# A change to a kernel

A Trainium2 kernel in raw Bass. Each change is traced through the code before it is run; then its result is given, and at the end why.

## The inputs

From the reference program:

~~~python
kernel_name = 'mk_vit_tower_cls_d2_tok_img2048_r4_3a06da'
~~~

The reference program's inputs, by name, type and shape:

~~~text
x: float32 [32, 64, 64, 2]
cls_tok: float32 [1, 1, 512]
L0_tok_A: float32 [64, 64, 64, 2]
L0_tok_B: float32 [64, 64, 2]
L0_tok_log_dt: float32 [64, 1]
L0_attn_norm_w: float32 [512]
L0_attn_in_proj_w: float32 [2048, 512]
L0_attn_conv_w: float32 [1024, 1, 4]
L0_attn_conv_b: float32 [1024]
L0_attn_x_proj_w: float32 [33, 1024]
L0_attn_dt_w: float32 [1024, 1]
L0_attn_dt_b: float32 [1024]
L0_attn_A_log: float32 [1024, 16]
L0_attn_D_param: float32 [1024]
L0_attn_out_proj_w: float32 [512, 1024]
L0_ffn_router_w: float32 [32, 512]
L0_ffn_gate_w: float32 [32, 192, 512]
L0_ffn_up_w: float32 [32, 192, 512]
L0_ffn_down_w: float32 [32, 512, 192]
L1_attn_W_qkv: float32 [1536, 512]
L1_attn_W_o: float32 [512, 512]
L1_ffn_weight: float32 [512, 512]
L1_ffn_bias: float32 [512]
~~~

## The kernel

This version passes the check below. Parts that the changes do not touch are left out, as marked.

~~~python
from contextlib import ExitStack
import concourse.bass as bass
from concourse import mybir
F32 = mybir.dt.float32
ALU = mybir.AluOpType
ACT = mybir.ActivationFunctionType
AX = mybir.AxisListType
P = 128
HEADS = 64
NS = 64
BATCH = 32
TOK = HEADS + 1
T = BATCH * TOK
D = 512
FT = D // P
def ssm_kernels(nc, hT, ident, A_rows, A_cols, B_in, C_in, log_dt, cls_tok, slots_d, after):
# ... lines 17 to 20 left out
    with ExitStack() as ctx:
        def sb(name, shape):
            return ctx.enter_context(nc.sbuf_tensor(name, shape, F32))
        def sem(name):
            return ctx.enter_context(nc.semaphore(name))
# ... lines 26 to 46 left out
        zero = sb("a_zero", [P, 4, D])
        bank = [ctx.enter_context(nc.psum_tensor(f"a_bank{i}", [P, 512], F32)) for i in range(8)]
# ... lines 49 to 100 left out
        def _(act):
            act.wait_ge(small_in, 48)
            act.activation(dth[:, :], dth[:, :], ACT.Exp).then_inc(dt_ready, 1)
            def group(g):
                with act.Fori(0, NIT) as it:
                    for u in range(4):
                        act.wait_ge(x_done, (g * NIT + it) * 4 + u + 1)
                        act.activation(U[:, 4 * u:4 * u + 4, 0:P], bank[4 + u % 2][:, :].rearrange("p (h n) -> p h n", h=4),
                                       ACT.Copy).then_inc(x_ready, 1)
                for s in range(STEPS):
                    m = 1 << s
                    for q in range(UQ):
                        act.wait_ge(uv_done, g * (UQ * STEPS) + s * UQ + q + 1)
                        got = bank[q % 4][:, :].rearrange("p (h n) -> p h n", h=2)
                        act.activation(U[:, 2 * q:2 * q + 2, 0:P], got[:, :, 0:P], ACT.Copy).then_inc(u_ready, 1)
                        act.activation(U[:, 2 * q:2 * q + 2, P + m:P + 2 * m], got[:, :, P:P + m],
                                       ACT.Copy).then_inc(u_ready, 1)
                hv = hT[:, :, :].rearrange("p j (c t) -> p j c t", t=TOK)
                for f in range(4):
                    act.wait_ge(k_done, g * 4 + f + 1)
                    act.activation(hv[:, :, :, bass.ds(g * GH + (1 + 4 * f), 4)],
                                   bank[f][:, :].rearrange("p (h j c) -> p j c h", h=4, j=FT), ACT.Copy).then_inc(k_ready, 1)
# ... lines 123 to 126 left out
        def _(pe):
            pe.wait_ge(setup, 5)
            def turn_sums(g):
                pe.wait_ge(prep, g * PREP + 6)
                pe.transpose(bank[6][0:2 * GH, 0:P], rs[:, :], ident[:, :]).then_inc(norms_t, 1)
# ... lines 132 to 200 left out
        def _(dve):
            dve.memset(signs[:, :], -1.0).then_inc(setup, 1)
            dve.memset(ones[:, :], 1.0).then_inc(setup, 1)
            dve.tensor_scalar(two_i[:, :], ident[:, :], 2.0, None, ALU.mult).then_inc(setup, 1)
# ... lines 205 to 216 left out
            hv = hT[:, :, :].rearrange("p j (c t) -> p j c t", t=TOK)
# ... lines 218 to 223 left out
            def prepare(g, step):
# ... lines 225 to 233 left out
                elif step == 2:
                    dve.wait_ge(prep, base + 1)
                    dve.tensor_tensor(AT[:, :, :], AT[:, :, :], heads(ident[:, :]), ALU.add).then_inc(prep, 1)
                elif step == 3:
                    dve.wait_ge(prep, base + 2)
                    dve.tensor_tensor(rawU[:, :, :], rawU[:, :, :], heads(ident[:, :]), ALU.add).then_inc(prep, 1)
                elif step == 4:
                    dve.wait_ge(prep, base + 4)
                    dve.tensor_reduce(rs[:, 0:GH], AT[:, :, :], AX.X, ALU.add, apply_absolute_value=True).then_inc(prep, 1)
                elif step == 5:
                    dve.tensor_reduce(rs[:, GH:2 * GH], rawU[:, :, :], AX.X, ALU.add, apply_absolute_value=True).then_inc(prep, 1)
                elif step == 6:
                    dve.wait_ge(norms_t, 2 * g + 1)
                    dve.tensor_reduce(m32[:, :], bank[6][0:2 * GH, 0:P], AX.X, ALU.max).then_inc(prep, 1)
                    dve.wait_ge(prep, base + 7)
                    dve.tensor_scalar(dg[:, :], ident[0:2 * GH, 0:2 * GH], m32[:, 0:1], None, ALU.mult).then_inc(prep, 1)
# ... lines 250 to 256 left out
            def group(g, last=False):
# ... lines 258 to 281 left out
                for M in (U, V):
                    dve.scalar_tensor_tensor(out=M[:, :, 0:P], in0=M[:, :, 0:P], scalar=2.0, in1=heads(ident[:, :]),
                                             op0=ALU.mult, op1=ALU.subtract).then_inc(g_ready, 1)
                for s in range(STEPS - 1):
                    for q in range(UQ):
                        dve.wait_ge(uv_done, g * (UQ * STEPS) + s * UQ + q + 1)
                        got = bank[4 + q % 4][:, :].rearrange("p (h n) -> p h n", h=2)
                        if s == 0:
                            dve.tensor_tensor(L[:, 2 * q:2 * q + 2, 0, :], got[:, :, P:P + BATCH],
                                              V[:, 2 * q:2 * q + 2, P:P + BATCH], ALU.add).then_inc(v_ready, 1)
# ... lines 292 to 307 left out
GB = 4
GT = GB * TOK
NG = BATCH // GB
DI = 2 * D
# ... lines 312 to 314 left out
KC = 4
EPS = 1e-5
MB = 2
MT = MB * TOK
# ... lines 319 to 326 left out
class MambaWeights:
    def __init__(self, nc, ctx):
        def sb(name, shape):
            return ctx.enter_context(nc.sbuf_tensor("m_" + name, shape, F32))
        self.w_in = sb("w_in", [P, FT, 2 * DI])
        self.w_out = sb("w_out", [P, ET, D])
# ... lines 333 to 338 left out
        self.Dp = sb("D", [P, ET])
        self.norm_w = sb("norm_w", [P, FT])
        self.loaded = ctx.enter_context(nc.semaphore("m_weights"))
# ... lines 342 to 347 left out
def mamba(nc, hT, ident, mean_w, xs_d, w):
# ... lines 349 to 352 left out
    with ExitStack() as ctx:
        def sb(name, shape):
            return ctx.enter_context(nc.sbuf_tensor("m_" + name, shape, F32))
        def sem(name):
            return ctx.enter_context(nc.semaphore("m_" + name))
        w_in, w_out, w_x, conv_w, conv_b = w.w_in, w.w_out, w.w_x, w.conv_w, w.conv_b
        dt_w, dt_b, A, Dp, norm_w, weights = w.dt_w, w.dt_b, w.A, w.Dp, w.norm_w, w.loaded
# ... lines 360 to 366 left out
        scale = sb("scale", [P, 2, MT])
        eps = sb("eps", [P, 2])
# ... lines 369 to 380 left out
        py = [ctx.enter_context(nc.psum_tensor(f"m_py{i}", [P, 512], F32)) for i in range(2)]
# ... lines 382 to 396 left out
        def images(ap):
            return ap.rearrange("p (b t) -> p b t", t=TOK)
# ... lines 399 to 418 left out
        def _(pe):
            def mean(q, bank):
                for k in range(FT):
                    mm = pe.matmul(py[bank][:, MT:2 * MT], mean_w[:, :], hT[:, k, bass.ds(q * MT, MT)], start=(k == 0), stop=(k == FT - 1))
                mm.then_inc(mean_done, 1)
            def var(q, bank):
                pe.wait_ge(sq_ready, q + 1)
                for k in range(FT):
                    mm = pe.matmul(py[bank][:, MT:2 * MT], mean_w[:, :], sq[:, k, :], start=(k == 0), stop=(k == FT - 1))
# ... lines 428 to 470 left out
            def turn(g, b, first=False, last=False, more=True):
                for u in range(NU):
# ... lines 473 to 482 left out
                    for n in range(HN):
                        mm = pe.matmul(py[k % 2][:, 0:MT], ident[:, :], hs[u % NB][:, n, :],
# ... lines 485 to 500 left out
            pe.wait_ge(weights, 16 * 10)
# ... lines 502 to 524 left out
        def _(act):
            act.wait_ge(weights, 16 * 10)
# ... lines 527 to 532 left out
            def log_var(q, first=False):
# ... lines 534 to 537 left out
                act.activation(scale[:, 0, :], variance[:, :], ACT.Ln, bias=eps[:, 0:1]).then_inc(ln_ready, 1)
                act.activation(scale[:, 1, :], variance[:, :], ACT.Ln, bias=eps[:, 1:2], scale=1.0 + EPS).then_inc(ln_ready, 1)
            def root(q):
                act.wait_ge(ln_ready, q * 2 + 2)
                act.activation(scale[:, :, :], scale[:, :, :], ACT.Exp, scale=-0.5).then_inc(scale_ready, 1)
            def tap_piece(q, b, j):
                act.wait_ge(in_done, q * 2 * NP + j + 1)
                for at, e in enumerate(PIECES[j]):
                    act.activation(xc[b][:, e, :], pw[j][:, at * MT:(at + 1) * MT], ACT.Identity, bias=conv_b[:, e:e + 1],
                                   scale=conv_w[:, e, KC - 1:KC]).then_inc(tap0, 1)
# ... lines 548 to 555 left out
            def take_xs(q, first=False):
# ... lines 557 to 560 left out
                act.activation(xs[:, :], pw[0][0:XP, 0:MT], ACT.Copy).then_inc(xs_ready, 1)
            def steps(q, b, first=False):
                act.wait_ge(s_done, q + 1)
                for e in range(ET):
                    act.activation(dt[b][:, e, :], pw[1][:, 0:MT], ACT.Identity, bias=dt_b[:, e:e + 1],
                                   scale=dt_w[:, e:e + 1]).then_inc(x_ready, 1)
# ... lines 567 to 571 left out
                act.activation(ex[:, :, :], ex[:, :, :], ACT.Exp, scale=-1.0).then_inc(ln_steps, 1)
# ... lines 573 to 577 left out
            def turn(g, b, first=False, last=False, more=True):
                act.wait_ge(dt_ready, g + 1)
                for u in range(NU):
# ... lines 581 to 585 left out
                    for n in range(HN):
                        at = k * ST + half * HN + n
                        act.activation(images(dA[u % NB][:, n, :])[:, :, 1:TOK], images(dt[b][:, k, :])[:, :, 1:TOK],
                                       ACT.Exp, scale=A[:, at:at + 1]).then_inc(dA_ready, 1)
# ... lines 590 to 605 left out
            for k in range(FT // 2, FT):
                act.activation(w_in[:, k, :], w_in[:, k, :], ACT.Identity, scale=norm_w[:, k:k + 1]).then_inc(scaled, 1)
# ... lines 608 to 625 left out
        def _(pool):
# ... lines 627 to 631 left out
            def residual(q, step):
                if step == 0:
                    pool.wait_ge(scale_ready, q + 1)
                    pool.tensor_tensor(sq[:, :, :], dev[:, :, :], scale[:, 0, :].unsqueeze(1).broadcast_to([P, FT, MT]),
                                       ALU.mult).then_inc(n_ready, 1)
                else:
                    here = hT[:, :, bass.ds(q * MT, MT)]
                    pool.wait_ge(n_ready, q + 1)
                    pool.tensor_tensor(here, here, sq[:, :, :], ALU.add).then_inc(n_added, 1)
            def log_step(q, b, step):
# ... lines 642 to 647 left out
                elif step == 2:
                    pool.wait_ge(log_steps, q * 3 + 2)
                    pool.tensor_tensor(lp[:, :, :], lp[:, :, :], e1[:, :, :], ALU.add).then_inc(log_steps, 1)
                else:
                    pool.wait_ge(log_steps, q * 3 + 3)
                    pool.tensor_tensor(dt[b][:, :, :], dt[b][:, :, :], lp[:, :, :], ALU.add).then_inc(dt_ready, 1)
# ... lines 654 to 678 left out
        def _(dve):
            dve.sem_inc(h_ready, 4)
            dve.memset(eps[:, 0:1], EPS).then_inc(zeros_set, 1)
            dve.memset(eps[:, 1:2], EPS * EPS).then_inc(zeros_set, 1)
            for i in range(NB):
                dve.memset(dA[i][:, :, :].rearrange("p n (b t) -> p n b t", t=TOK)[:, :, :, 0], 0.0).then_inc(zeros_set, 1)
# ... lines 685 to 696 left out
            def scale_x(q, b):
                dve.wait_ge(scale_ready, q + 1)
                dve.tensor_tensor(xg[b][:, :, :], dev[:, :, :], scale[:, 1, :].unsqueeze(1).broadcast_to([P, FT, MT]),
                                  ALU.mult).then_inc(xg_ready, 1)
            def conv_piece(q, b, j):
# ... lines 702 to 704 left out
                for s in range(1, KC):
                    for at, e in enumerate(PIECES[j]):
                        to = images(xc[b][:, e, :])[:, :, s:TOK]
                        if s > 1:
                            dve.wait_ge(taps, done + n * (s - 2) + at + 1)
                        dve.scalar_tensor_tensor(out=to, in0=images(pw[j][:, at * MT:(at + 1) * MT])[:, :, 0:TOK - s],
                                                 scalar=conv_w[:, e, KC - 1 - s:KC - s], in1=to,
                                                 op0=ALU.mult, op1=ALU.add).then_inc(conv_ready if s == KC - 1 else taps, 1)
# ... lines 713 to 724 left out
            def add_tiles(g, part):
# ... lines 726 to 730 left out
                dve.tensor_tensor(here, here, pw[2 - 2 * part][:, 0:n * MT].rearrange("p (j t) -> p j t", t=MT), ALU.add).then_inc(h_ready, 1)
            def turn(g, b, first=False, last=False, more=True):
                for u in range(NU):
# ... lines 734 to 750 left out
                    dve.tensor_tensor_scan(hs[u % NB][:, :, :].rearrange("p n t -> p (n t)"),
                                           dA[u % NB][:, :, :].rearrange("p n t -> p (n t)"), bu, 0.0,
                                           ALU.mult, ALU.add).then_inc(scanned, 1)
# ... lines 754 to 767 left out
            dve.wait_ge(weights, 16 * 10)
# ... lines 769 to 778 left out
            for k in range(ET):
                dve.tensor_scalar(skip[:, k, :], ident[:, :], Dp[:, k:k + 1], None, ALU.mult).then_inc(skip_set, 1)
# ... lines 781 to 795 left out
I = 192
TT = 104
NT = T // TT
CT = 4 * TT
# ... lines 800 to 804 left out
def route(nc, hT, ident, mean_w, router_d, tri_d, iota_e_d, iota_j_d, first_d, x_tok, weight, slot, tile_end, tile_slot, tile_need, pairs):
    with ExitStack() as ctx:
        def sb(name, shape, dt=F32):
            return ctx.enter_context(nc.sbuf_tensor("r_" + name, shape, dt))
        def pb(name):
            return ctx.enter_context(nc.psum_tensor("r_" + name, [P, 512], F32))
        def sem(name):
            return ctx.enter_context(nc.semaphore("r_" + name))
# ... lines 813 to 817 left out
        first = sb("first", [P, E, NT])
        eps = sb("eps", [P, 1])
        xl = [sb(f"xl{i}", [P, FT, CT]) for i in range(2)]
# ... lines 821 to 824 left out
        which = sb("which", [TT, NT, 8], mybir.dt.uint32)
# ... lines 826 to 845 left out
        lg_done, lg_ready, tr_done, tr_ready, eps_set = map(sem, ("lg_done", "lg_ready", "tr_done", "tr_ready", "eps_set"))
# ... lines 847 to 854 left out
        def _(pe):
            pe.wait_ge(loaded, 16 * 5)
            def mean(c):
                for k in range(FT):
                    mm = pe.matmul(bm[:, 0:CT], mean_w[:, :], hT[:, k, bass.ds(c * CT, CT)], start=(k == 0), stop=(k == FT - 1))
                mm.then_inc(mean_done, 1)
            def chunk(c, b, more=True):
                pe.wait_ge(sq_ready, c + 1)
                for k in range(FT):
                    mm = pe.matmul(bv[:, 0:CT], mean_w[:, :], sq[:, k, :], start=(k == 0), stop=(k == FT - 1))
# ... lines 865 to 869 left out
                for q in range(4):
                    for k in range(FT):
                        mm = pe.matmul(bl[0:TT, q * E:(q + 1) * E], xl[b][:, k, q * TT:(q + 1) * TT], router[:, k, :],
                                       start=(k == 0), stop=(k == FT - 1))
                mm.then_inc(lg_done, 1)
                for q in range(4):
                    pe.wait_ge(tr_ready, c * 4 + q + 1)
                    for k in range(FT):
                        mm = pe.transpose(bt[q][0:TT, k * P:(k + 1) * P], xl[b][:, k, q * TT:(q + 1) * TT], ident[:, :])
# ... lines 879 to 893 left out
        def _(act):
            act.sem_inc(tr_ready, 4)
            act.wait_ge(eps_set, 2)
            def square(c, b):
                act.wait_ge(dev_ready, c + 1)
                act.activation(sq[:, :, :], xl[b][:, :, :], ACT.Square).then_inc(sq_ready, 1)
            def chunk(c, b, more=True):
                act.wait_ge(var_done, c + 1)
                act.activation(rstd[:, :], bv[:, 0:CT], ACT.Sqrt, bias=eps[:, 0:1]).then_inc(sd_ready, 1)
                if more:
                    square(c + 1, 1 - b)
                for q in range(4):
                    act.wait_ge(tr_done, c * 4 + q + 1)
                    act.activation(x_tok[:, bass.ds(c * 4 + q, 1), :], bt[q][0:TT, :].unsqueeze(1), ACT.Copy).then_inc(tr_ready, 1)
# ... lines 908 to 915 left out
        def _(dve):
            dve.sem_inc(lg_ready, 1)
            dve.memset(eps[:, :], EPS).then_inc(eps_set, 1)
            dve.memset(ones[:, :], 1.0).then_inc(eps_set, 1)
            def deviations(c, b, first=False):
# ... lines 921 to 923 left out
                dve.tensor_tensor(xl[b][:, :, :], hT[:, :, bass.ds(c * CT, CT)], bm[:, 0:CT].unsqueeze(1).broadcast_to([P, FT, CT]),
                                  ALU.subtract).then_inc(dev_ready, 1)
            def chunk(c, b, more=True):
# ... lines 927 to 929 left out
                dve.tensor_tensor(xl[b][:, :, :], xl[b][:, :, :], rstd[:, :].unsqueeze(1).broadcast_to([P, FT, CT]),
# ... lines 931 to 957 left out
            dve.tensor_reduce(chosen[:, :, :], hot[:, :, :, :].rearrange("p n k e -> p n e k"), AX.X, ALU.add).then_inc(step, 1)
            dve.wait_ge(exp_ready, 1)
            dve.tensor_reduce(wsum[:, :], weight[:, :, :], AX.X, ALU.add).then_inc(step, 1)
# ... lines 961 to 970 left out
            dve.tensor_tensor_scan(upto[:, :, :].rearrange("p e n -> p (e n)"), first[:, :, :].rearrange("p e n -> p (e n)"),
                                   total[:, :, :].rearrange("p e n -> p (e n)"), 0.0, ALU.mult, ALU.add).then_inc(step, 1)
            dve.wait_ge(step, 9)
            dve.tensor_scalar(tiles[:, :], upto[:, :, NT - 1], 1.0 / P, (P - 1) / P - 0.5 + 0.5 / P, ALU.mult, ALU.add).then_inc(step, 1)
            dve.wait_ge(step, 10)
            dve.tensor_scalar(tiles[:, :], tiles[:, :], ROUND, -ROUND, ALU.add, ALU.add).then_inc(step, 1)
# ... lines 977 to 979 left out
            dve.tensor_tensor_scan(ends[:, :], first[:, 0, 1:2].broadcast_to([P, E]), tiles[:, :], 0.0, ALU.mult, ALU.add).then_inc(step, 1)
# ... lines 981 to 987 left out
            dve.tensor_tensor(offs[:, :, :], upto[0:TT, :, :], base[0:TT, :].unsqueeze(2).broadcast_to([TT, E, NT]), ALU.add).then_inc(step, 1)
            dve.wait_ge(step, 18)
            for half in range(2):
                n = slice(half * (NT // 2), (half + 1) * (NT // 2))
                dve.tensor_tensor(pos[:, n, :], offs[:, :, n].rearrange("p e n -> p n e"),
                                  bt[half][0:TT, 0:HALF].rearrange("p (n e) -> p n e", e=E), ALU.add).then_inc(step, 1)
# ... lines 994 to 997 left out
            dve.tensor_reduce(slotf[:, :, :], hot[:, :, :, :], AX.X, ALU.add).then_inc(step, 1)
# ... lines 999 to 1003 left out
            dve.tensor_reduce(te[:, :], cmp[:, :, :], AX.X, ALU.add).then_inc(step, 1)
# ... lines 1005 to 1007 left out
            dve.tensor_scalar(tq[:, :], te[:, :], 1.0 / RING, -(RING - 1) / (2 * RING), ALU.mult, ALU.add).then_inc(step, 1)
            dve.wait_ge(step, 30)
            dve.tensor_scalar(tq[:, :], tq[:, :], ROUND, -ROUND, ALU.add, ALU.add).then_inc(step, 1)
            dve.wait_ge(step, 31)
            dve.scalar_tensor_tensor(out=tile_slot[:, :], in0=tq[0:1, :], scalar=-float(RING), in1=te[0:1, :],
                                     op0=ALU.mult, op1=ALU.add).then_inc(step, 1)
            dve.tensor_scalar(half_tiles[:, :], ends[0:1, E - 1:E], 0.5, -0.75, ALU.mult, ALU.add).then_inc(step, 1)
            dve.wait_ge(step, 33)
            dve.tensor_scalar(pairs[:, :], half_tiles[:, :], ROUND, -ROUND, ALU.add, ALU.add).then_inc(step, 1)
            dve.tensor_scalar(tile_need[:, :], te[0:1, :], 1.0, 48.0, ALU.add, ALU.mult).then_inc(step, 1)
def experts(nc, ident, x_tok, slot, tile_end, tile_slot, tile_need, pairs, w_gu_d, w_d0_d, w_d1_d, slots_d):
    I2 = I - P
    with ExitStack() as ctx:
        def sb(name, shape):
            return ctx.enter_context(nc.sbuf_tensor("e_" + name, shape, F32))
        def pb(name):
            return ctx.enter_context(nc.psum_tensor("e_" + name, [P, 512], F32))
        def sem(name):
            return ctx.enter_context(nc.semaphore("e_" + name))
        w_gu = sb("w_gu", [P, RING * FT, 2 * I])
        w_d = sb("w_d", [P, RING * 2, D])
        x = [sb(f"x{i}", [P, D]) for i in range(2)]
# ... lines 1030 to 1033 left out
        y = [sb(f"y{i}", [P, D]) for i in range(2)]
# ... lines 1035 to 1037 left out
        pY = [pb(f"pY{i}") for i in range(2)]
# ... lines 1039 to 1076 left out
        def _(pe):
            def ring_of(j):
                return pe.value_load(tile_slot[0:1, bass.ds(j, 1)], min_val=0, max_val=RING - 1)
            def turn_x(j, r, pair):
                pe.wait_ge(x_in[r], pair * 16 + 16)
                for k in range(FT):
                    mm = pe.transpose(pX[r][:, k * P:(k + 1) * P], x[r][:, k * P:(k + 1) * P], ident[:, :])
# ... lines 1084 to 1093 left out
            def turn_h(j, r):
                pe.wait_ge(h_ready, j + 1)
                pe.transpose(pH[r][:, 0:P], h[r][:, 0:P], ident[:, :])
                pe.transpose(pH[r][0:I2, P:2 * P], h[r][:, P:I], ident[:, :]).then_inc(h_turned, 1)
            def down(j, r):
# ... lines 1099 to 1101 left out
                pe.matmul(pY[r][:, :], hTr[r][:, 0, :], w_d[:, bass.ds(ring * 2, 1), :], start=True, stop=False)
                pe.matmul(pY[r][:, :], hTr[r][0:I2, 1, :], w_d[0:I2, bass.ds(ring * 2 + 1, 1), :],
# ... lines 1104 to 1120 left out
        def _(act):
# ... lines 1122 to 1127 left out
            def store(j, r, pair):
                act.wait_ge(y_done, j + 1)
                act.wait_ge(y_out[r], pair * 16 + 16)
                act.activation(y[r][:, :], pY[r][:, :], ACT.Copy).then_inc(y_ready, 1)
# ... lines 1132 to 1143 left out
            for r in range(2):
                act.wait_ge(y_out[r], more * 16 + 32)
                act.activation(y[r][:, 0:1], y[r][:, 0:1], ACT.Copy)
# ... lines 1147 to 1171 left out
DH = D // AH
HQ = P // DH
EPS_W = 1e-10
def batch_of(q):
    def tiles_until(n):
        return -(-n * GT // TT)
    return list(range(tiles_until(q), tiles_until(q + 1))) if q < NG else []
def combine_attention_and_linear(nc, hT, ident, mean_w, weight, slot, y_d, w_qk_d, w_v_d, w_o_d, w_f_d, bias_d, cos_d, sin_d, out_d):
# ... lines 1180 to 1183 left out
    with ExitStack() as ctx:
        def sb(name, shape):
            return ctx.enter_context(nc.sbuf_tensor("t_" + name, shape, F32))
        def sem(name):
            return ctx.enter_context(nc.semaphore("t_" + name))
        w_qk = sb("w_qk", [P, FT, 2 * D])
        w_v = sb("w_v", [P, FT, D])
        w_o = sb("w_o", [P, FT, D])
        w_f = sb("w_f", [P, FT, D])
        w_t = sb("w_t", [P, FT, D])
        bias = sb("bias", [P, FT])
        cos = sb("cos", [P, GT])
        sin = sb("sin", [P, GT])
        absum = sb("absum", [P, 1])
        scale = sb("scale", [P, 2])
        mask = sb("mask", [TOK, HB * TOK])
        eps = sb("eps", [P, 1])
        xl = [sb(f"xl{i}", [P, FT, GT]) for i in range(2)]
        sq = [sb(f"sq{i}", [P, FT, GT]) for i in range(2)]
        rstd = [sb(f"rstd{i}", [P, GT]) for i in range(2)]
        raw = sb("raw", [P, 2 * FT, GT])
# ... lines 1205 to 1210 stand in the diff
        den = [sb(f"den{i}", [TOK, AH]) for i in range(2)]
        PT = [sb(f"PT{i}", [TOK, 8, TOK]) for i in range(2)]
        yT = sb("yT", [P, FT, GT])
        ho = sb("ho", [P, FT, GT])
        got = [ctx.enter_context(nc.sbuf_tensor(f"t_got{i}", [TT, D], F32)) for i in range(3 * TOPK)]
        acc = [ctx.enter_context(nc.sbuf_tensor(f"t_acc{i}", [TT, D], F32)) for i in range(3)]
        pS = ctx.enter_context(nc.psum_tensor("t_pS", [P, 3, 512], F32))
        pT = ctx.enter_context(nc.psum_tensor("t_pT", [P, 2, 512], F32))
# ... lines 1219 to 1230 stand in the diff
            sem, ("pt_done", "pt_ready", "y_done", "y_ready", "o_done", "h_ready", "f_done", "out_ready", "stored"))
        got_in = [sem(f"got_in{i}") for i in range(3 * TOPK)]
        taken, turned, added = map(sem, ("taken", "turned", "added"))
        block = ctx.enter_context(nc.Block())
        def place(c):
            batch = next(b for b in map(batch_of, range(NG)) if c in b)
            return batch.index(c)
        def users(c):
# ... lines 1239 to 1245 stand in the diff
            for g in range(NG):
                sp.wait_ge(out_ready, g * FT + FT)
                sp.dma_start(out_d[:, :, bass.ds(g * GT, GT)], ho[:, :, :]).then_inc(stored, 16)
            sp.wait_ge(stored, 16 * NG + 16)
        @block.gpsimd
        def _(pool):
            pool.memset(mask[:, :], 0.0).then_inc(mask_set, 1)
            pool.wait_ge(mask_set, 1)
            pool.affine_select(out=mask[:, :], in_=mask[:, :], compare_op=ALU.is_ge, fill=-3.0e38, base=0,
                               pattern=[[0, HB], [-1, TOK]], channel_multiplier=1).then_inc(mask_set, 1)
            pool.sem_inc(stored, 16)
            def gather(c):
                for k in range(TOPK):
                    at = place(c) * TOPK + k
                    if users(c):
                        pool.wait_ge(taken, users(c)[-1] * TOPK + k + 1)
                    pool.indirect_dma_start(got[at][:, :], None, y_d,
                                            bass.IndirectOffsetOnAxis(ap=slot[:, c, k:k + 1], axis=0)).then_inc(got_in[at], 16)
            def times_sin(q):
                pool.wait_ge(rot_steps, q * 2 + 2)
                pool.tensor_tensor(sh[:, :, :], sh[:, :, :], sin[:, :].unsqueeze(1).broadcast_to([P, 2 * FT, GT]),
                                   ALU.mult).then_inc(sin_ready, 1)
            def turn(g, last=False):
                for b in range(GB):
# ... lines 1270 to 1277 stand in the diff
                gather(c)
            times_sin(0)
            for c in batch_of(2):
                gather(c)
            for g in range(NG):
# ... lines 1283 to 1291 stand in the diff
                    mm = pe.transpose(pR[bank][:, k * TT:(k + 1) * TT], acc[place(c)][:, k * P:(k + 1) * P], ident[0:TT, 0:TT])
                mm.then_inc(turned, 1)
            def mean(n, q):
                for k in range(FT):
                    mm = pe.matmul(pR[1 - n][:, 0:GT], mean_w[:, :], hT[:, k, bass.ds(q * GT, GT)], start=(k == 0), stop=(k == FT - 1))
                mm.then_inc(mean_done[n], 1)
            def var(n, q):
                pe.wait_ge(sq_ready[n], q + 1)
                for k in range(FT):
                    mm = pe.matmul(pR[1 - n][:, 0:GT], mean_w[:, :], sq[n][:, k, :], start=(k == 0), stop=(k == FT - 1))
                mm.then_inc(var_done[n], 1)
            def project(bank, w, m, x, done):
                for k in range(FT):
                    mm = pe.matmul(pR[bank][:, 0:GT], w[:, k, m * P:(m + 1) * P], x[:, k, :], start=(k == 0), stop=(k == FT - 1))
                mm.then_inc(done, 1)
            def linear(g, more):
                pe.wait_ge(ln_ready[1], g + 1)
                for m in range(FT):
                    if m == 1 and more:
                        pe.wait_ge(sd_ready[0], g + 3)
                    if m == 1 and batch_of(g + 3):
                        pe.wait_ge(added, batch_of(g + 3)[-1] + 1)
                    if m == 0 and batch_of(g + 3):
                        pe.wait_ge(added, batch_of(g + 3)[1] + 1)
                    if m >= 2:
                        pe.wait_ge(out_ready, g * FT + m - 1)
                    project(m % 2, w_f, m, xl[1], f_done)
            def q_k(q, part, first=False):
                if part == 0:
                    pe.wait_ge(ln_ready[0], q + 1)
                for m in range(4 * part, 4 * part + 4):
                    if m >= 2:
                        pe.wait_ge(qk_ready, q * 2 * FT + m - 1)
                    elif not first:
                        pe.wait_ge(out_ready, (q - 2) * FT + m + 3)
# ... lines 1327 to 1341 stand in the diff
                    pe.wait_ge(rope_ready, g + 1)
                    pe.wait_ge(v_ready, g * GB + GB)
                pe.wait_ge(s_ready, 2 * (g * GB + b) + 2)
                def score(bank, at):
                    i, r = BANKS[bank][at]
                    return pe.matmul(pS[0:TOK, bank, at * TOK:(at + 1) * TOK],
                                     qk[r * DH:(r + 1) * DH, i, b * TOK:(b + 1) * TOK],
                                     qk[r * DH:(r + 1) * DH, FT + i, b * TOK:(b + 1) * TOK], start=True, stop=True)
                for bank in range(2):
                    for at in range(FT):
                        mm = score(bank, at)
                mm.then_inc(rows_done, 1)
                for at in range(FT):
                    score(2, at)
                pe.wait_ge(rows_done, g * GB + b + 1)
# ... lines 1357 to 1360 left out
            def values(g, b):
                pe.wait_ge(p_ready, g * GB + b + 1)
                for half in range(2):
                    n = 2 * b + half
                    pe.wait_ge(pt_ready, g * 2 * GB + n + 1)
                    for at in range(8 * half, 8 * half + 8):
                        mm = pe.transpose(pT[0:TOK, at // 4 % 2, at % 4 * TOK:(at % 4 + 1) * TOK], S[b % 2][:, at, :],
                                          ident[0:TOK, 0:TOK])
                    mm.then_inc(pt_done, 1)
                for half in range(2):
                    pe.wait_ge(pt_ready, g * 2 * GB + 2 * b + half + 2)
                    if half == 0:
                        pe.wait_ge(y_ready, g * GB + b + 1)
                    for at in range(8 * half, 8 * half + 8):
                        i, r = ORDER[at]
                        h = i * HQ + r
                        mm = pe.matmul(pY[r * DH:(r + 1) * DH, i * TOK:(i + 1) * TOK], v[b][:, h * DH:(h + 1) * DH],
                                       PT[half][:, at % 8, :], start=True, stop=True)
                mm.then_inc(y_done, 1)
            def turn(g, first=False, last=False):
                batch = batch_of(g + 2)
# ... lines 1382 to 1402 left out
                    if not first:
                        pe.wait_ge(sd_ready[1], g)
                    turn_sum(batch[1], 0)
                if len(batch) > 2:
                    pe.wait_ge(sd_ready[0], g + 2)
                    turn_sum(batch[2], 1)
                values(g, 1)
                if not first:
                    linear(g - 1, not last)
                scores(g, 3)
                if not last:
                    q_k(g + 1, 0, first)
# ... lines 1415 to 1420 stand in the diff
                pe.wait_ge(y_ready, g * GB + GB + 1)
                for m in range(FT):
                    if m >= 2:
                        pe.wait_ge(h_ready, g * FT + m - 1)
                    elif not last:
                        pe.wait_ge(v_ready, (g + 1) * GB + m + 3)
# ... lines 1427 to 1433 stand in the diff
                turn_sum(c, c % 2)
# ... lines 1435 to 1443 stand in the diff
            for g in range(NG):
                turn(g, first=g == 0, last=g == NG - 1)
            pe.wait_ge(h_ready, NG * FT)
            mean(1, NG - 1)
            var(1, NG - 1)
            linear(NG - 1, False)
        @block.scalar
        def _(act):
# ... lines 1452 to 1458 stand in the diff
            def root(n, q):
                act.wait_ge(var_done[n], q + 1)
                act.activation(rstd[n][:, :], pR[1 - n][:, 0:GT], ACT.Sqrt, bias=eps[:, 0:1]).then_inc(sd_ready[n], 1)
            def take_qk(q, part, first=False):
                if part == 0 and not first:
                    act.wait_ge(rope_ready, q)
# ... lines 1465 to 1470 stand in the diff
                    act.activation(v[b][:, :], pR[b % 2][0:TOK, :], ACT.Copy).then_inc(v_ready, 1)
            def exps(g, b):
                act.wait_ge(sub_ready, g * GB + b + 1)
                act.activation(S[b % 2][:, :, :], S[b % 2][:, :, :], ACT.Exp).then_inc(exp_ready, 1)
            def take_image(g, b, first):
                for half in range(2):
                    act.wait_ge(pt_done, g * 2 * GB + 2 * b + half + 1)
                    if b or not first:
                        act.wait_ge(y_done, g * GB + b)
                    act.activation(PT[half][:, :, :].rearrange("p (i n) k -> p i (n k)", i=2),
                                   pT[0:TOK, :, 0:HQ * TOK], ACT.Copy).then_inc(pt_ready, 1)
                if b == 0 and not first:
                    act.wait_ge(o_done, g * FT)
                act.wait_ge(y_done, g * GB + b + 1)
                act.activation(yT[:, :, b * TOK:(b + 1) * TOK], pY[:, 0:FT * TOK].rearrange("p (i q) -> p i q", i=FT),
                               ACT.Copy).then_inc(y_ready, 1)
            def turn(g, first=False, last=False):
# ... lines 1488 to 1492 left out
                exps(g, 1)
                if not first:
                    root(1, g - 1)
                if not last:
                    root(0, g + 1)
                take_image(g, 0, first)
                take_image(g, 1, first)
                exps(g, 2)
                if not last:
                    take_qk(g + 1, 0)
                exps(g, 3)
# ... lines 1504 to 1509 stand in the diff
            square(0, 0)
# ... lines 1511 to 1516 stand in the diff
            square(1, NG - 1)
# ... lines 1518 to 1529 stand in the diff
                dve.reciprocal(scale[:, 1:2], scale[:, 1:2]).then_inc(wt, 1)
                dve.wait_ge(wt, 5)
                dve.tensor_scalar(w_t[:, :, :], w_f[:, :, :], scale[:, 1:2], ROUND, ALU.mult, ALU.add).then_inc(wt, 1)
                dve.wait_ge(wt, 6)
                dve.tensor_scalar(w_t[:, :, :], w_t[:, :, :], -ROUND, -1.0, ALU.add, ALU.max).then_inc(wt, 1)
                dve.wait_ge(wt, 7)
                dve.tensor_scalar(w_t[:, :, :], w_t[:, :, :], 1.0, scale[:, 0:1], ALU.min, ALU.mult).then_inc(wt, 1)
                dve.wait_ge(wt, 8)
                dve.tensor_tensor(w_t[:, :, :], w_t[:, :, :], w_f[:, :, :], ALU.subtract).then_inc(wt, 1)
                dve.wait_ge(wt, 9)
                dve.tensor_tensor(w_f[:, :, :], w_f[:, :, :], w_t[:, :, :], ALU.add).then_inc(wt, 1)
            def weighted_sum(c):
                for k in range(TOPK):
# ... lines 1543 to 1548 left out
                    else:
                        dve.wait_ge(taken, c * TOPK + k)
                        dve.scalar_tensor_tensor(out=acc[place(c)][:, :], in0=got[at][:, :], scalar=weight[:, c, k:k + 1],
                                                 in1=acc[place(c)][:, :], op0=ALU.mult, op1=ALU.add).then_inc(taken, 1)
            def add_sum(c, bank):
                dve.wait_ge(turned, c + 1)
                to = hT[:, :, c * TT:(c + 1) * TT]
                dve.tensor_tensor(to, to, pR[bank][:, 0:FT * TT].rearrange("p (k t) -> p k t", k=FT), ALU.add).then_inc(added, 1)
            def deviations(n, q, first=False):
                dve.wait_ge(mean_done[n], q + 1)
                if n == 0 and not first:
                    dve.wait_ge(v_ready, q * GB)
                dve.tensor_tensor(xl[n][:, :, :], hT[:, :, bass.ds(q * GT, GT)],
                                  pR[1 - n][:, 0:GT].unsqueeze(1).broadcast_to([P, FT, GT]), ALU.subtract).then_inc(dev_ready[n], 1)
            def normalize(n, q):
# ... lines 1564 to 1566 left out
                dve.tensor_tensor(xl[n][:, :, :], xl[n][:, :, :], rstd[n][:, :].unsqueeze(1).broadcast_to([P, FT, GT]),
                                  ALU.mult).then_inc(ln_ready[n], 1)
            def rotate(q):
                dve.wait_ge(qk_ready, q * 2 * FT + 2 * FT)
                dve.tensor_tensor(qc[:, :, :], raw[:, :, :], cos[:, :].unsqueeze(1).broadcast_to([P, 2 * FT, GT]),
# ... lines 1572 to 1574 left out
            def end_rotation(q, first=False):
                if not first:
                    dve.wait_ge(s_done, q * GB)
                dve.wait_ge(sin_ready, q + 1)
                dve.wait_ge(rot_steps, q * 2 + 1)
                dve.tensor_tensor(qk[:, :, :], qc[:, :, :], sh[:, :, :], ALU.add).then_inc(rope_ready, 1)
                dve.wait_ge(rope_ready, q + 1)
            def open_scores(g, b):
                n = g * GB + b + 1
                dve.wait_ge(s_done, n)
                if b >= 2:
                    dve.wait_ge(pt_done, g * 2 * GB + 2 * b - 2)
                dve.scalar_tensor_tensor(out=S[b % 2][:, 0:2 * HB, :].rearrange("p (j h) k -> p j (h k)", j=2),
                                         in0=pS[0:TOK, 0:2, 0:HB * TOK], scalar=DH ** -0.5,
                                         in1=mask[:, :].unsqueeze(1).broadcast_to([TOK, 2, HB * TOK]),
                                         op0=ALU.mult, op1=ALU.add).then_inc(s_ready, 1)
                dve.scalar_tensor_tensor(out=S[b % 2][:, 2 * HB:AH, :].rearrange("p h k -> p (h k)"),
                                         in0=pS[0:TOK, 2, 0:FT * TOK], scalar=DH ** -0.5, in1=mask[:, 0:FT * TOK],
                                         op0=ALU.mult, op1=ALU.add).then_inc(s_ready, 1)
                dve.wait_ge(s_ready, 2 * n + 2)
                dve.tensor_reduce(top[b % 2][:, :], S[b % 2][:, :, :], AX.X, ALU.max).then_inc(top_ready, 1)
            def close_scores(g, b):
                n = g * GB + b + 1
                s = S[b % 2][:, :, :]
                dve.wait_ge(exp_ready, n)
                dve.tensor_reduce(den[b % 2][:, :], s, AX.X, ALU.add).then_inc(den_steps, 1)
# ... lines 1601 to 1603 left out
                dve.tensor_tensor(s, s, den[b % 2][:, :].unsqueeze(2).broadcast_to([TOK, AH, TOK]), ALU.mult).then_inc(p_ready, 1)
            def result(g):
                dve.wait_ge(stored, g * 16 + 16)
                for m in range(FT):
                    dve.wait_ge(f_done, g * FT + m + 1)
                    dve.scalar_tensor_tensor(out=ho[:, m, :], in0=pR[m % 2][:, 0:GT], scalar=bias[:, m:m + 1],
                                             in1=hT[:, m, bass.ds(g * GT, GT)], op0=ALU.add, op1=ALU.add).then_inc(out_ready, 1)
            def turn(g, first=False, last=False):
                batch = batch_of(g + 2)
# ... lines 1613 to 1636 left out
                    end_rotation(g + 1)
                for c in batch_of(g + 3):
                    weighted_sum(c)
                for m in range(FT):
                    dve.wait_ge(o_done, g * FT + m + 1)
                    here = hT[:, m, bass.ds(g * GT, GT)]
                    dve.tensor_tensor(here, here, pR[m % 2][:, 0:GT], ALU.add).then_inc(h_ready, 1)
                dve.wait_ge(h_ready, g * FT + FT)
            for c in batch_of(0):
                weighted_sum(c)
                if c >= 1:
                    add_sum(c - 1, (c - 1) % 2)
# ... lines 1649 to 1661 stand in the diff
            dve.wait_ge(wt, 10)
            for g in range(NG):
                turn(g, first=g == 0, last=g == NG - 1)
            deviations(1, NG - 1)
            normalize(1, NG - 1)
            result(NG - 1)
def constants(nc, ident, mean_w):
    with ExitStack() as ctx:
        zeroed = ctx.enter_context(nc.semaphore("const_zeroed"))
        block = ctx.enter_context(nc.Block())
        @block.gpsimd
        def _(pool):
            pool.memset(mean_w[:, :], 1.0 / D)
            pool.memset(ident[:, :], 0.0).then_inc(zeroed, 1)
            pool.wait_ge(zeroed, 1)
            pool.affine_select(out=ident[:, :], in_=ident[:, :], compare_op=ALU.not_equal, fill=1.0, base=0,
                               pattern=[[-1, P]], channel_multiplier=1)
def tower(nc, a, out):
    I32 = mybir.dt.int32
    with ExitStack() as ctx:
        def sb(name, shape, dt=F32):
            return ctx.enter_context(nc.sbuf_tensor(name, shape, dt))
# ... lines 1684 to 1686 left out
        ident = sb("ident", [P, P])
        mean_w = sb("mean_w", [P, P])
        slots = dram("slots", [SLOTS * P, D])
        xs = dram("xs", [2 * ST, MT])
        constants(nc, ident, mean_w)
        with ExitStack() as mixer:
            w = MambaWeights(nc, mixer)
            ssm_kernels(nc, hT, ident, a["A_rows"], a["A_cols"], a["ssm_B"], a["ssm_C"], a["log_dt"], a["cls_tok"], slots,
                        lambda sp: w.load(sp, a))
            mamba(nc, hT, ident, mean_w, xs, w)
        with ExitStack() as after_moe:
            weight = after_moe.enter_context(nc.sbuf_tensor("weight", [TT, NT, TOPK], F32))
            slot = after_moe.enter_context(nc.sbuf_tensor("slot", [TT, NT, TOPK], mybir.dt.uint32))
            with ExitStack() as moe:
                def msb(name, shape, dt=F32):
                    return moe.enter_context(nc.sbuf_tensor(name, shape, dt))
                x_tok = msb("x_tok", [TT, NT, D])
# ... lines 1704 to 1707 left out
                route(nc, hT, ident, mean_w, a["router"], a["tri"], a["iota_e"], a["iota_j"], a["first"],
                      x_tok, weight, slot, tile_end, tile_slot, tile_need, pairs)
                experts(nc, ident, x_tok, slot, tile_end, tile_slot, tile_need, pairs, a["gate_up_w"], a["down_w0"], a["down_w1"], slots)
            combine_attention_and_linear(nc, hT, ident, mean_w, weight, slot, slots, a["qk_w"], a["v_w"], a["o_w"], a["lin_w"],
                                         a["lin_b"], a["cos"], a["sin"], out)
def _layout(np, x, cls_tok, L0_tok_A, L0_tok_B, L0_tok_log_dt, L0_attn_norm_w, L0_attn_in_proj_w, L0_attn_conv_w,
# ... lines 1714 to 1727 left out
    ang = np.repeat(np.arange(TOK, dtype=np.float32)[:, None] * inv[None, :], 2, axis=-1)
    sign = np.tile(np.array([-1.0, 1.0], np.float32), DH // 2)[:, None]
    return {
# ... lines 1731 to 1740 left out
        "qk_w": tiles(L1_attn_W_qkv[:2 * D].T), "v_w": tiles(L1_attn_W_qkv[2 * D:].T), "o_w": tiles(L1_attn_W_o.T),
        "lin_w": tiles(L1_ffn_weight.T), "lin_b": tiles(L1_ffn_bias),
        "cos": np.tile(np.cos(ang).T, (HQ, GB)).astype(np.float32), "sin": np.tile(np.sin(ang).T * sign, (HQ, GB)).astype(np.float32),
        "tri": (np.arange(TT)[:, None] < np.arange(TT)[None, :]).astype(np.float32),
        "iota_e": np.tile(np.arange(E, dtype=np.float32), (TT, 1)), "iota_j": np.tile(np.arange(SLOTS, dtype=np.float32), (P, 1)),
        "first": np.tile((np.arange(NT) != 0).astype(np.float32), (P, E, 1)),
    }
def kernel(**inputs):
# ... lines 1749 to 1761 left out
    return _np.ascontiguousarray(got.transpose(2, 1, 0)).reshape(BATCH, TOK, D)
~~~

## The check

Each version is built for the chip and then run in the instruction-level simulator with its race detector on. The run must end, and the outputs must be finite and agree with the reference within bounds. A version can fail by a data race, a semaphore race, a deadlock, NaN or inf, wrong values, a read of memory that it has not written, or a refusal by the build. The simulator fills memory that was never written with NaN and refuses most reads of bytes that still belong to an earlier tile.

## Change 1, to the kernel above

~~~diff
--- before.py
+++ after.py
@@ -1205,6 +1205,7 @@
         qk = sb("qk", [P, 2 * FT, GT])
         qc = sb("qc", [P, 2 * FT, GT])
         sh = sb("sh", [P, 2 * FT, GT])
+        vT = sb("vT", [P, FT, GT])
         v = [sb(f"v{i}", [TOK, D]) for i in range(GB)]
         S = [sb(f"S{i}", [TOK, AH, TOK]) for i in range(2)]
         top = [sb(f"top{i}", [TOK, AH]) for i in range(2)]
@@ -1219,12 +1220,13 @@
         pY = ctx.enter_context(nc.psum_tensor("t_pY", [P, 512], F32))
         pR = [ctx.enter_context(nc.psum_tensor(f"t_pR{i}", [P, 512], F32)) for i in range(2)]
         weights, mask_set, wt = map(sem, ("weights", "mask_set", "wt"))
+        eps_set = sem("eps_set")
         mean_done, dev_ready, sq_ready, var_done, sd_ready, rstd_ready, ln_ready = (
             [sem(f"{what}{i}") for i in range(2)]
             for what in ("mean_done", "dev_ready", "sq_ready", "var_done", "sd_ready", "rstd_ready", "ln_ready"))
         qk_done, qk_ready, v_done, v_ready, rot_steps, sin_ready, rope_ready = map(
             sem, ("qk_done", "qk_ready", "v_done", "v_ready", "rot_steps", "sin_ready", "rope_ready"))
-        rows_done = sem("rows_done")
+        rows_done, vt_done, vt_ready = sem("rows_done"), sem("vt_done"), sem("vt_ready")
         s_done, s_ready, top_ready, sub_ready, exp_ready, den_steps, p_ready = map(
             sem, ("s_done", "s_ready", "top_ready", "sub_ready", "exp_ready", "den_steps", "p_ready"))
         pt_done, pt_ready, y_done, y_ready, o_done, h_ready, f_done, out_ready, stored = map(
@@ -1239,7 +1241,7 @@
             return [t for t in range(c) if place(t) == place(c)]
         @block.sync
         def _(sp):
-            for t, d in ((w_f, w_f_d), (w_qk, w_qk_d), (w_v, w_v_d), (w_o, w_o_d)):
+            for t, d in ((w_qk, w_qk_d), (w_v, w_v_d), (w_f, w_f_d), (w_o, w_o_d)):
                 sp.dma_start(t[:, :, :], d).then_inc(weights, 16)
             for t, d in ((bias, bias_d), (cos, cos_d), (sin, sin_d)):
                 sp.dma_start(t[:, :], d).then_inc(weights, 16)
@@ -1270,8 +1272,8 @@
                     pool.wait_ge(top_ready, g * GB + b + 1)
                     pool.tensor_tensor(S[b % 2][:, :, :], S[b % 2][:, :, :],
                                        top[b % 2][:, :].unsqueeze(2).broadcast_to([TOK, AH, TOK]), ALU.subtract).then_inc(sub_ready, 1)
-                    if b < len(batch_of(g + 3)):
-                        gather(batch_of(g + 3)[b])
+                    for c in batch_of(g + 3)[0 if b == 1 else 2:b + 1] if b else []:
+                        gather(c)
                 if not last:
                     times_sin(g + 1)
             for c in batch_of(0) + batch_of(1):
@@ -1283,9 +1285,6 @@
                 turn(g, last=g == NG - 1)
         @block.tensor
         def _(pe):
-            pe.wait_ge(wt, 1)
-            pe.matmul(pY[:, 0:1], mean_w[:, :], absum[:, :], start=True, stop=True).then_inc(wt, 1)
-            pe.wait_ge(weights, 7 * 16)
             def turn_sum(c, bank):
                 pe.wait_ge(taken, c * TOPK + TOPK)
                 for k in range(FT):
@@ -1327,15 +1326,21 @@
                     elif q == 1:
                         pe.wait_ge(added, batch_of(2)[1 + m] + 1)
                     project(m % 2, w_qk, m, xl[0], qk_done)
+            def v_columns(q):
+                for m in range(FT):
+                    if m < 2:
+                        pe.wait_ge(qk_ready, q * 2 * FT + 2 * FT - 1 + m)
+                    else:
+                        pe.wait_ge(vt_ready, q * FT + m - 1)
+                    project(m % 2, w_v, m, xl[0], vt_done)
             def values_of(q):
                 for b in range(GB):
                     if b < 2:
-                        pe.wait_ge(qk_ready, q * 2 * FT + 2 * FT - 1 + b)
+                        pe.wait_ge(vt_ready, q * FT + FT)
                     else:
                         pe.wait_ge(v_ready, q * GB + b - 1)
-                    for k in range(FT):
-                        mm = pe.matmul(pR[b % 2][0:TOK, :], xl[0][:, k, b * TOK:(b + 1) * TOK], w_v[:, k, :],
-                                       start=(k == 0), stop=(k == FT - 1))
+                    for m in range(FT):
+                        mm = pe.transpose(pR[b % 2][0:TOK, m * P:(m + 1) * P], vT[:, m, b * TOK:(b + 1) * TOK], ident[:, :])
                     mm.then_inc(v_done, 1)
             def scores(g, b):
                 if b == 0:
@@ -1415,6 +1420,7 @@
                 values(g, 2)
                 if not last:
                     q_k(g + 1, 1)
+                    v_columns(g + 1)
                 values(g, 3)
                 if not last:
                     values_of(g + 1)
@@ -1427,7 +1433,6 @@
                     else:
                         pe.wait_ge(out_ready, (g - 1) * FT + m + 3)
                     project(m % 2, w_o, m, yT, o_done)
-            pe.wait_ge(wt, 3)
             for c in batch_of(0):
                 if c >= 2:
                     pe.wait_ge(added, c - 1)
@@ -1435,9 +1440,13 @@
             pe.wait_ge(added, len(batch_of(0)))
             mean(0, 0)
             var(0, 0)
+            pe.wait_ge(weights, 7 * 16)
             q_k(0, 0, first=True)
             q_k(0, 1)
+            v_columns(0)
             values_of(0)
+            pe.wait_ge(wt, 1)
+            pe.matmul(pY[:, 0:1], mean_w[:, :], absum[:, :], start=True, stop=True).then_inc(wt, 1)
             for b, c in enumerate(batch_of(1)):
                 pe.wait_ge(v_ready, GB - 1 + b)
                 turn_sum(c, b)
@@ -1452,7 +1461,7 @@
             act.sem_inc(s_ready, 2)
             act.sem_inc(pt_ready, 1)
             act.sem_inc(y_ready, 1)
-            act.wait_ge(wt, 3)
+            act.wait_ge(eps_set, 1)
             def square(n, q):
                 act.wait_ge(dev_ready[n], q + 1)
                 act.activation(sq[n][:, :, :], xl[n][:, :, :], ACT.Square).then_inc(sq_ready[n], 1)
@@ -1465,6 +1474,12 @@
                 for m in range(4 * part, 4 * part + 4):
                     act.wait_ge(qk_done, q * 2 * FT + m + 1)
                     act.activation(raw[:, m, :], pR[m % 2][:, 0:GT], ACT.Copy).then_inc(qk_ready, 1)
+            def take_columns(q, first=False):
+                if not first:
+                    act.wait_ge(v_done, q * GB)
+                for m in range(FT):
+                    act.wait_ge(vt_done, q * FT + m + 1)
+                    act.activation(vT[:, m, :], pR[m % 2][:, 0:GT], ACT.Copy).then_inc(vt_ready, 1)
             def take_v(q):
                 for b in range(GB):
                     act.wait_ge(v_done, q * GB + b + 1)
@@ -1504,6 +1519,7 @@
                 take_image(g, 2, first)
                 if not last:
                     take_qk(g + 1, 1)
+                    take_columns(g + 1)
                 take_image(g, 3, first)
                 if not last:
                     take_v(g + 1)
@@ -1511,6 +1527,7 @@
             root(0, 0)
             take_qk(0, 0, first=True)
             take_qk(0, 1)
+            take_columns(0, first=True)
             take_v(0)
             for g in range(NG):
                 turn(g, first=g == 0, last=g == NG - 1)
@@ -1518,12 +1535,10 @@
             root(1, NG - 1)
         @block.vector
         def _(dve):
-            dve.memset(eps[:, :], EPS)
-            dve.wait_ge(weights, 16 * 7)
-            dve.tensor_reduce(absum[:, :], w_f[:, :, :], AX.XY, ALU.add, apply_absolute_value=True).then_inc(wt, 1)
-            dve.wait_ge(wt, 2)
-            dve.tensor_scalar(scale[:, 0:1], pY[:, 0:1], 1.0 / D, None, ALU.mult).then_inc(wt, 1)
+            dve.memset(eps[:, :], EPS).then_inc(eps_set, 1)
             def ternary():
+                dve.wait_ge(wt, 2)
+                dve.tensor_scalar(scale[:, 0:1], pY[:, 0:1], 1.0 / D, None, ALU.mult).then_inc(wt, 1)
                 dve.wait_ge(wt, 3)
                 dve.tensor_scalar(scale[:, 1:2], scale[:, 0:1], EPS_W, None, ALU.add).then_inc(wt, 1)
                 dve.wait_ge(wt, 4)
@@ -1649,13 +1664,15 @@
             add_sum(2, 0)
             deviations(0, 0, first=True)
             normalize(0, 0)
-            ternary()
             for c in batch_of(1):
                 weighted_sum(c)
+            dve.wait_ge(weights, 16 * 7)
+            dve.tensor_reduce(absum[:, :], w_f[:, :, :], AX.XY, ALU.add, apply_absolute_value=True).then_inc(wt, 1)
             rotate(0)
             end_rotation(0, first=True)
             for b, c in enumerate(batch_of(1)):
                 add_sum(c, b)
+            ternary()
             for c in batch_of(2):
                 weighted_sum(c)
             dve.wait_ge(mask_set, 2)
~~~

### Trace

1. Diff in order.
- New SBUF `vT` [P, FT, GT].
- New semaphores `eps_set`, `vt_done`, `vt_ready`.
- Sync: weight load order becomes w_qk, w_v, w_f, w_o.
- Pool `turn`: the gather rule for `batch_of(g + 3)` becomes a slice of the batch chosen by b; it touches `got[...]`, `got_in[...]`, `taken`.
- PE: the absum matmul into `pY[:, 0:1]` moves after `values_of(0)`, and the weights wait moves before `q_k(0, 0)`.
- PE: new `v_columns` on pR[0]/pR[1]; `values_of` now transposes `vT`.
- PE: calls added in the prologue and in `turn`; the `wt` 3 wait is removed.
- ACT: `eps_set` replaces the `wt` wait; new `take_columns`, called in the prologue and in `turn`.
- DVE: eps memset increments `eps_set`; the absum reduce and scale move; `ternary()` goes after `add_sum` of batch 1.

2. Space. `vT` adds 4 x 260 x 4 = 4160 bytes per partition. TOPK is defined in a left-out line, so the full total cannot be formed. With TOPK = 2 the printed buffers come to about 191 KB against about 208 KiB usable. Nothing printed points to an overflow.

3. Does `v_columns` overwrite a bank still being read? For q = 0: m=0 writes pR[0] after `qk_ready` 7 (column 6, bank 0, taken). m=1 writes pR[1] after 8 (column 7, bank 1). m=2 waits `vt_ready` 1 and m=3 waits 2, each the previous reader of its bank. For q = 3 the numbers are 31, 32, 13, 14, the same pattern. Then `values_of` waits `vt_ready` q*4+4, so both banks are free and all of `vT` is written. b=2 and b=3 wait `v_ready` q*4+1 and q*4+2. The banks are in order.

4. Is `vT` overwritten early? `take_columns(q)` waits `v_done` q*4, the total after group q-1's four images, each signalled by its last transpose. TensorE matmuls complete in program order, so that increment covers the earlier transposes. The first call has no earlier reader. Closed by `act.wait_ge(v_done, q * GB)`.

5. Shapes and values. `project` gives [128 outputs, 260 tokens]. The transpose takes [128, 65] with ident [128, 128] to pR[0:65, m*128:(m+1)*128]. So v[t, m*128+p] is the same product as the removed matmuls; 512 fp32 fill one bank. No group accumulates across transposes, so clearing the bits does no harm.

6. Does xl[0] survive until `v_columns` ends? `deviations(0, q)` waits `v_ready` q*GB, which lies after `values_of(q - 1)` and so after its columns.

7. Does the `wt` chain hang? DVE absum gives 1; PE, after `values_of(0)`, waits 1 and gives 2; DVE `ternary` waits 2, scale gives 3, and the later steps run to 10. PE's two `turn_sum` calls for tiles 3 and 4 come after that matmul and wait on `v_ready` from ACT, never on `ternary`. DVE's `rotate(0)` and `end_rotation(0)` need `qk_ready` and `sin_ready`; both come without `ternary`. ACT needs only `eps_set`. No cycle shows.

8. Is `pY` rewritten before DVE reads column 0? `values(0, 0)` needs `p_ready` 1, which DVE posts after `ternary`. Are the weights loaded when read? PE waits 7*16 before `q_k(0, 0)`, and DVE waits 16*7 before absum and `rotate`. Pool reads `sin` after `rot_steps`, behind that DVE wait. These hold.

9. Pool gathers: `for c in batch_of(g + 3)[0 if b == 1 else 2:b + 1] if b else []`. The slice's lower bound is 0 for b=1 and 2 otherwise; its upper bound is b+1. By hand, with `for b in range(GB)`:
- b=0: nothing.
- b=1: [0:2], the first two tiles.
- b=2: [2:3], the third tile, if there is one.
- b=3: [2:4], again the third tile, if there is one.

Batch lengths from ceil(n*260/104): boundaries 0, 3, 5, 8, 10, 13, 15, 18, 20. At g=0, `batch_of(3)` = [8, 9], so b=2 and b=3 are empty. At g=1, `batch_of(4)` = [10, 11, 12]: b=2 gathers tile 12 and b=3 gathers tile 12 again. g=3 repeats it with tile 17.

10. Does anything order the two gathers of tile 12? place(12) = 2, so `at` = 2*TOPK + k for both. users(12) = [2, 7], and both wait only `taken` >= 7*TOPK + k + 1, long met. Between them Pool waits `top_ready` for image 3, which says nothing of the first DMA. The Trainium skill's DMA page states that two DMAs through one queue are not ordered and that only a wait on the first's completion semaphore orders them. No Pool wait on `got_in[at]` is printed in `gather`. So two DMA writes of `got[at]` are unordered.

11. Does the DVE read escape? `weighted_sum(12)` comes in turn 1's tail, and its wait on `got_in` is in left-out lines. The passing code's single gathers make the tile's count 48 (tiles 2, 7, 12). The second gather raises it to 64. A wait sized for 48 leaves the second DMA's write of `got[at]` unordered with the reads `in0=got[at][:, :]`; `taken` guards only re-use after tile 7. This is a second unordered pair on the same bytes. The count can also be filled by a mixture of the two DMAs' increments, a semaphore race, and tile 17's wait would be met early.

12. Was the duplicate intended for a later tile? Each batch has at most three tiles, so b=3 never names a fourth; the repetition has no other effect.

13. Weighing. The new V path and moved ternary hold up. The fault is the second gather of tile 12 at g=1, b=3: two unordered writes of `got[2*TOPK + k]`, then DVE reads beside the second. It arises on every schedule, and the overlapping write comes before the ill-counted wait can matter. The forecast is a data race, with a semaphore race on `got_in` as the next most likely report.

Verdict before the run: it fails with a data race (chance of passing: 4 in 100).

### Result

The version failed with a data race.

~~~text
RaceCondition: Single-core race (core 0)
WRITE(t_got8) without proper synchronization with prior op WRITE(t_got8) that updates t_got_in8 to 48, but this WRITE only waited on t_got_in8 >= 32. Both are SDMA packets (numbered per (queue, engine) ring, over the whole run, in the order their producers registered them): prior is packets on SWDGE queue 0 (qPoolDynamic) engines 0,1,2,3,4,5,6,7,8,9,10,11,12 (#234 on engine 0); current is packets on SWDGE queue 0 (qPoolDynamic) engines 0,4,5,6,7,8,9,10,11,12,13,14,15 (#238 on engine 0): the two DMAs spray these bytes over their engines differently (or the simulator does not know which engine m [cut]
Prior Instruction I-9682 :  PL DMACopy out=[dt.float32@t_got8_set:[[512, 104], [1, 512]]] in=[dt.float32@slots_set:[[512, 12288], [1, 512]], dt.uint32@slot_set+48:[[80, 104], [1, 1]], R[Pool_last_index_9680]] queue=qPoolDynamic mode=Copy oob_is_err=True cce_op=AluOpType.bypass single_packet=False ant_dge_precooked=False  update:S[t_got_in8]+=16
Current Instruction I-9700 :  PL DMACopy out=[dt.float32@t_got8_set:[[512, 104], [1, 512]]] in=[dt.float32@slots_set:[[512, 12288], [1, 512]], dt.uint32@slot_set+48:[[80, 104], [1, 1]], R[Pool_last_index_9698]] queue=qPoolDynamic mode=Copy oob_is_err=True cce_op=AluOpType.bypass single_packet=False ant_dge_precooked=False  update:S[t_got_in8]+=16
~~~

## Trying a fix

Step 9 found this fault. The message's `t_got8` and `slot_set+48` are tile 12, k = 0, with TOPK = 4. The prior write brings `t_got_in8` to 48; the current one waited only for 32. The lower bound must follow b beyond image 1.

~~~diff
--- before.py
+++ after.py
@@ -1273,5 +1273,5 @@
                     pool.tensor_tensor(S[b % 2][:, :, :], S[b % 2][:, :, :],
                                        top[b % 2][:, :].unsqueeze(2).broadcast_to([TOK, AH, TOK]), ALU.subtract).then_inc(sub_ready, 1)
-                    for c in batch_of(g + 3)[0 if b == 1 else 2:b + 1] if b else []:
+                    for c in batch_of(g + 3)[0 if b == 1 else b:b + 1] if b else []:
                         gather(c)
                 if not last:
~~~

The slices become [0:2], [2:3] and [3:4], the last always empty, so each tile is gathered once and each `got_in` counts as in the passing code. Gathering two tiles at image 1 needs only `taken` counts of the preceding batch, posted a turn earlier, so no deadlock shows. TOPK = 4 puts the space near 203 KB, but the build accepted it. The remaining risk is a fault in the V path or the moved ternary that the race hid. Chance of passing: 93 in 100.

The patched version passed the check.

The run confirms that the gather slice was the whole fault reported. The patch cures it: batches hold two or three tiles, so [0:2], [2:3] and the empty [3:4] issue each tile once. It gives up nothing of the change and adds no wait. No other printed gather repeats a tile. The V path and the moved ternary passed with it, though no run tested those hunks alone, and the patched version was not run on a chip.

## Why change 1 failed

The deciding rule is on the Trainium skill's DMA page: the queue does not order two DMA writes to the same bytes; the issuing engine must wait for the first one's completion before it issues the second. A wait on a semaphore that is posted behind such a wait serves as well. Before the change, `if b < len(batch_of(g + 3))` gathered each tile once, and a later gather into the same buffer waited for `taken`, likely posted behind the left-out wait on `got_in`.

On a chip (not run) the two writes carry identical bytes, but the extra 16 is harmful: the passing version only reaches 64 at tile 17, so its unseen wait can ask no more, and the duplicate already supplies 64. DVE could read `got8` before tile 17's rows land.

The trace in hindsight. The forecast before the first run was right, by the reported cause. Steps 9 and 10 decided it and hold: step 9 by running the slice over every b, step 10 by finding that neither the `taken` wait in `gather` nor the `top_ready` wait between the two gathers covers the first DMA.

Step 2's "With TOPK = 2" was a guess; the message implies 4, which adds 12288 bytes of `got` per partition, and the build still succeeded. Step 11 rested on left-out wait lines; its semaphore concern was not reported, and the patched version does not have it, since each tile is gathered once there. The pass also settles the doubts on `v_columns`, `vT` and the `wt` chain for the checker.

To carry over. When a change redistributes DMA gathers over loop trips by slicing, list the items taken at every trip for each batch length; an item taken twice writes its buffer twice, unordered unless a wait that covers the first DMA's completion stands before the second, and in either case it shifts the completion counts.
